# A change to a kernel

A Trainium2 kernel in raw Bass. Each change is traced through the code before it is run; then its result is given, and at the end why.

## The inputs

From the reference program:

~~~python
kernel_name = 'mk_metaformer_d2_conv_nhwc256_r2_6b2faf'
~~~

The reference program's inputs, by name, type and shape:

~~~text
x: float32 [1, 64, 128, 128]
L0_conv_z: float32 [1, 128, 128, 64]
L0_conv_mask: float32 [1, 64, 128]
L0_conv_ln_s_w: float32 [128]
L0_conv_ln_s_b: float32 [128]
L0_conv_ln_z_w: float32 [64]
L0_conv_ln_z_b: float32 [64]
L0_conv_w_z: float32 [64, 8]
L0_conv_w_q: float32 [128, 256]
L0_conv_w_k: float32 [128, 256]
L0_conv_w_v: float32 [128, 256]
L0_conv_w_g: float32 [128, 256]
L0_conv_b_g: float32 [256]
L0_conv_w_o: float32 [256, 128]
L0_conv_b_o: float32 [128]
L0_ffn_W_gat: float32 [128, 16]
L0_ffn_att_src: float32 [4, 4]
L0_ffn_att_dst: float32 [4, 4]
L0_ffn_b_gat: float32 [16]
L0_ffn_ln_gamma: float32 [16]
L0_ffn_ln_beta: float32 [16]
L0_ffn_W1: float32 [4, 128, 256]
L0_ffn_b1: float32 [4, 256]
L0_ffn_W2: float32 [4, 256, 128]
L0_ffn_b2: float32 [4, 128]
L0_ffn_edge_index: int32 [2, 524288]
L1_conv_Wqk: float32 [128, 1024]
L1_conv_bqk: float32 [1024]
L1_conv_Wv: float32 [128, 512]
L1_conv_bv: float32 [512]
L1_conv_Wproj: float32 [512, 128]
L1_conv_bproj: float32 [128]
L1_ffn_router_w: float32 [8, 128]
L1_ffn_w1: float32 [8, 128, 128]
L1_ffn_b1: float32 [8, 128]
L1_ffn_w2: float32 [8, 128, 128]
L1_ffn_b2: float32 [8, 128]
~~~

## The kernel

This version passes the check below. Parts that the changes do not touch are left out, as marked.

~~~python
import math
from contextlib import ExitStack
import numpy as np
import concourse.bass as bass
from concourse import mybir
F32 = mybir.dt.float32
BF16 = mybir.dt.bfloat16
I32 = mybir.dt.int32
ALU = mybir.AluOpType
ACT = mybir.ActivationFunctionType
AX = mybir.AxisListType
ds = bass.ds
P = 128
F, T, C = 64, 128, 128
TOKENS = F * T
TILES = TOKENS // P
HEADS, DH = 8, 32
HD = HEADS * DH
# ... lines 19 to 21 left out
BANK = 512
GROUP = BANK // P
# ... lines 24 to 41 left out
class Chain:
    def __init__(self, engine, semaphore):
        self.engine, self.semaphore, self.steps = engine, semaphore, 0
    def __call__(self, instruction):
        self.steps += 1
        instruction.then_inc(self.semaphore, 1)
        self.engine.wait_ge(self.semaphore, self.steps)
def identity(nc, pool, tile, made, first):
    pool.memset(tile, 0.0).then_inc(made, 1)
    pool.wait_ge(made, first + 1)
# ... lines 52 to 65 left out
    link(nc.vector.scalar_tensor_tensor(out=spread, in0=spread, scalar=0.25, in1=spread,
                                        op0=ALU.mult, op1=ALU.mult))
    link(nc.vector.tensor_tensor(tmp, b[:, :, 2], b[:, :, 5], ALU.add))
    link(nc.vector.scalar_tensor_tensor(out=spread, in0=tmp, scalar=1.0 / C, in1=spread,
                                        op0=ALU.mult, op1=ALU.add))
def pair_bias(nc, sem, sb, A, X, PB, ident, mean, rstd):
    with ExitStack() as ctx:
        local = lambda n, s, d=F32: ctx.enter_context(nc.sbuf_tensor("sb_" + n, s, d))
# ... lines 74 to 81 left out
        pbc = local("pbc", [P, HEADS])
        tmp = local("stat_tmp", [P, 2, TILES])
        ptr = [ctx.enter_context(nc.psum_tensor(f"z_ptr{k}", [P, BANK], F32)) for k in range(2)]
        pzb = ctx.enter_context(nc.psum_tensor("pzb", [P, BANK], F32))
        pzb2 = ctx.enter_context(nc.psum_tensor("pzb2", [P, BANK], F32))
        pcc = ctx.enter_context(nc.psum_tensor("pcc", [P, BANK], F32))
        z_in, x_in, w_in = sem("z_in"), sem("x_in"), sem("zw_in")
# ... lines 89 to 95 left out
        X2 = X[:, :, :].rearrange("p s c -> p (s c)")
# ... lines 97 to 99 left out
        def _(sp):
            sp.dma_start(z[:, :], A["z"][0].rearrange("q k c -> q (k c)")).then_inc(z_in, 16)
            sp.wait_ge(wz_zero, 1)
            for k in range(2):
                sp.dma_start(wz[k * CZ:(k + 1) * CZ, k, :], A["w_z"]).then_inc(w_in, 16)
                sp.dma_start(wzr[k * CZ:(k + 1) * CZ, 0:1], A["ln_z_w"].unsqueeze(1)).then_inc(w_in, 16)
            sp.dma_start(wzr[0:CZ, 1:2], A["ln_z_b"].unsqueeze(1)).then_inc(w_in, 16)
            sp.wait_ge(z_in, 16)
            sp.wait_ge(w_in, 80)
        @block.scalar
        def _(act):
            act.dma_start(X[:, :, :], A["x"][0].rearrange("s r c -> r s c")).then_inc(x_in, 16)
# ... lines 112 to 125 left out
        def _(v):
# ... lines 127 to 130 left out
            nc.vector.tensor_tensor(zz, zz, zs[:, 0, :].unsqueeze(2).to_broadcast([P, T, CZ]),
                                    ALU.subtract).then_inc(zn, 1)
            v.wait_ge(x_in, 16)
            layer_statistics(nc, v, link, X2, bn, mean, rstd, tmp[:, 0, :])
            link(nc.vector.tensor_scalar(tmp[:, 1, :], rstd, EPS_C, None, ALU.add))
            v.sem_inc(x_var, 1)
            v.wait_ge(x_root, 1)
            link(nc.vector.reciprocal(tmp[:, 0, :], tmp[:, 0, :]))
            link(nc.vector.tensor_tensor(tmp[:, 1, :], tmp[:, 0, :], tmp[:, 0, :], ALU.mult))
            link(nc.vector.tensor_tensor(tmp[:, 1, :], tmp[:, 1, :], rstd, ALU.mult))
            link(nc.vector.tensor_copy(rstd, tmp[:, 0, :]))
# ... lines 142 to 144 left out
            link(nc.vector.reciprocal(tmp[:, 0, :], tmp[:, 0, :]))
            link(nc.vector.tensor_tensor(rstd, rstd, tmp[:, 0, :], ALU.mult))
            v.wait_ge(z_sq, 1)
            link(nc.vector.tensor_reduce(zs[:, 1, :], sqz, AX.X, ALU.add))
# ... lines 149 to 152 left out
            link(nc.vector.reciprocal(zs[:, 3, :], zs[:, 2, :]))
            nc.vector.tensor_tensor(zz, zz, zs[:, 3, :].unsqueeze(2).to_broadcast([P, T, CZ]),
                                    ALU.mult).then_inc(zn, 1)
            v.wait_ge(w_in, 80)
# ... lines 157 to 159 left out
            v.wait_ge(const_mm, 1)
            link(nc.vector.tensor_copy(pbc[:, :], pcc[:, 0:HEADS]))
            nc.vector.tensor_scalar(wz[:, :, :], wz[:, :, :], wzr[:, 0:1], None, ALU.mult)\
                .then_inc(w_scaled, 1)
            for g in range(T * CZ // (GROUP * P)):
                v.wait_ge(ztd, g + 1)
                if g >= 2:
                    v.wait_ge(zmm, g - 1)
                nc.vector.tensor_copy(ztr[:, g % 2, :], ptr[g % 2][:, :]).then_inc(zev, 1)
# ... lines 169 to 179 stand in the diff
            pe.wait_ge(w_in, 80)
            nc.tensor.matmul(pcc[:, 0:HEADS], b_bc[:, :], wz[0:CZ, 0, :], start=True, stop=True)\
                .then_inc(const_mm, 1)
            pe.wait_ge(id_made, 2)
            pe.wait_ge(w_scaled, 2)
            pe.wait_ge(zn, 3)
            n_groups = T * CZ // (GROUP * P)
            def turn(g):
                if g >= 2:
                    pe.wait_ge(zev, g - 1)
                for j in range(GROUP):
                    c = (g * GROUP + j) * P
                    last = nc.tensor.transpose(ptr[g % 2][:, j * P:(j + 1) * P], z[:, c:c + P], ident[:, :])
                last.then_inc(ztd, 1)
            def project(g):
                pe.wait_ge(zev, g + 1)
                for j in range(GROUP):
                    pair = g * GROUP + j
                    bank, col = (pzb, pair) if pair < 32 else (pzb2, pair - 32)
                    last = nc.tensor.matmul(bank[:, col * 16:col * 16 + 16],
                                            ztr[:, g % 2, j * P:(j + 1) * P],
                                            wz[:, :, :].rearrange("p a h -> p (a h)"), start=True, stop=True)
                last.then_inc(zmm, 1)
            turn(0)
            for g in range(1, n_groups):
# ... lines 205 to 261 stand in the diff
            def bias(s, u):
                nc.gpsimd.tensor_tensor(
                    BM[:, u, :, :], PB[:, :, :],
                    MB[:, ds(s * T, T)].unsqueeze(1).to_broadcast([P, HEADS, T]), ALU.add).then_inc(bias_made, 1)
            bias(0, 0)
            bias(1, 1)
            with pool.Fori(0, F // 2 - 1) as it:
                for u in range(2):
                    pool.wait_ge(logit_made, it * 2 + u + 1)
                    bias(it * 2 + u + 2, u)
# ... lines 272 to 452 stand in the diff
        SRC, DST = local("src", [P, ECOLS], I32), local("dst", [P, ECOLS], I32)
        TMP = local("key_tmp", [P, ECOLS], I32)
        CNT = local("counts", [P, 2 * BLOCKS])
        CNA = local("counts_max", [P, 2 * BLOCKS])
        PASS = local("passes", [P, 2, BLOCKS + 1], I32)
        M8, JOIN = local("max8", [P, SLOT]), local("join", [P, 1])
        iota_i = local("iota_i", [P, P], I32)
        LOHI = local("cl_lohi", [P, 2, 2 * SLOT], I32)
        OL, OH = local("onehot_lo", [P, 2, SLOT, P], BF16), local("onehot_hi", [P, 2, SLOT, TILES], BF16)
        pc = ctx.enter_context(nc.psum_tensor("p_count", [P, BANK], F32))
# ... lines 463 to 470 left out
        def _(sp):
            sp.dma_start(SRC[:, :], A["edge_index"][0].rearrange("(p e) -> p e", p=P)).then_inc(e_in, 16)
            sp.dma_start(DST[:, :], A["edge_index"][1].rearrange("(p e) -> p e", p=P)).then_inc(e_in, 16)
# ... lines 474 to 482 left out
        def _(v):
# ... lines 484 to 537 left out
            with v.Fori(0, nc_pairs) as i:
# ... lines 539 to 541 left out
                nc.vector.tensor_scalar(LOHI[:, 1, :], LOHI[:, 1, :], VALID >> 20, None, ALU.subtract).then_inc(decoded, 1)
# ... lines 543 to 569 left out
def turn_tokens(nc, sem, tag, ctx, X2, ident, mean, rstd, TT, W, width, OUT, eps, load_w):
    local = lambda n, s, d=F32: ctx.enter_context(nc.sbuf_tensor(f"sb_{tag}_{n}", s, d))
    pbank = lambda n: ctx.enter_context(nc.psum_tensor(f"{tag}_{n}", [P, BANK], F32))
    XN = local("xn", [P, 2, BANK])
# ... lines 574 to 578 left out
    w_in, chain, var, root = sem(tag + "_w_in"), sem(tag + "_chain"), sem(tag + "_var"), sem(tag + "_root")
    normed, turned, staged, kept = (sem(f"{tag}_{n}") for n in ("normed", "turned", "staged", "kept"))
# ... lines 581 to 583 left out
    def _(sp):
        sp.dma_start(W, load_w, allow_slow_non_contiguous=True).then_inc(w_in, 16)
        sp.wait_ge(w_in, 16)
    @block.scalar
    def _(act):
        act.wait_ge(var, 1)
        nc.scalar.activation(tmp[:, 0, :], tmp[:, 1, :], ACT.Sqrt).then_inc(root, 1)
        with act.Fori(0, GROUPS // 2) as i:
            for u in range(2):
                g = i * 2 + u
                act.wait_ge(turned, g + 1)
                nc.scalar.activation(TT[:, ds(g * BANK, BANK)], pt[u][:, :], ACT.Copy)
                act.wait_ge(mixed, i * 2)
                nc.scalar.activation(SG[:, u, :], pt[u][:, :], ACT.Copy).then_inc(staged, 1)
    @block.vector
    def _(v):
        link = Chain(v, chain)
# ... lines 601 to 609 left out
        with v.Fori(0, GROUPS // 2) as i:
            for u in range(2):
                g = i * 2 + u
                v.wait_ge(turned, i * 2)
# ... lines 614 to 621 left out
    def _(pe):
        pe.wait_ge(w_in, 16)
        with pe.Fori(0, GROUPS // 2) as i:
            for u in range(2):
# ... lines 626 to 630 left out
                last.then_inc(turned, 1)
# ... lines 632 to 639 left out
def graph_tables(nc, sem, A, H, GT, SRC_T, DST_T, LAST):
    with ExitStack() as ctx:
        local = lambda n, s, d=F32: ctx.enter_context(nc.sbuf_tensor("sb_gt_" + n, s, d))
        ATT = local("att", [P, 2, GF])
        PROD = local("prod", [P, TILES, GF])
        S, D = local("s", [P, TILES, GHEADS]), local("d", [P, TILES, GHEADS])
# ... lines 646 to 652 left out
        def _(sp):
            for k, n in enumerate(("att_src", "att_dst")):
                sp.dma_start(ATT[:, k, :], A[n].rearrange("h e -> (h e)").partition_broadcast(P)).then_inc(a_in, 16)
# ... lines 656 to 667 left out
        def _(act):
            act.wait_ge(args, 1)
            nc.scalar.activation(GT[:, :, 0:4], S[:, :, :], ACT.Exp).then_inc(exps, 1)
            nc.scalar.activation(GT[:, :, 4:8], S[:, :, :], ACT.Exp, scale=0.2).then_inc(exps, 1)
            act.wait_ge(args, 2)
            nc.scalar.activation(GT[:, :, 8:12], M[:, :, :], ACT.Exp).then_inc(exps, 1)
            nc.scalar.activation(GT[:, :, 12:16], D[:, :, :], ACT.Exp).then_inc(exps, 1)
# ... lines 675 to 702 left out
        local = lambda n, s, d=F32: ctx.enter_context(nc.sbuf_tensor("sb_ge_" + n, s, d))
# ... lines 704 to 826 left out
def graph_gates(nc, sem, A, H, GT, LAST, SUMS, CN, G):
    with ExitStack() as ctx:
        local = lambda n, s, d=F32: ctx.enter_context(nc.sbuf_tensor("sb_gg_" + n, s, d))
# ... lines 830 to 837 left out
        earlier = local("earlier", [P, 4, 4])
        SC, KEEP = local("sc", [P, TILES, 4]), local("keep", [P, TILES, 4])
# ... lines 840 to 902 left out
def run_experts(nc, sem, tag, X2, TT, G, experts, chunks, W1, b1, W2, b2, ident, store=None):
    with ExitStack() as ctx:
        local = lambda n, s, d=F32: ctx.enter_context(nc.sbuf_tensor(f"sb_{tag}_{n}", s, d))
        pbank = lambda n: ctx.enter_context(nc.psum_tensor(f"{tag}_{n}", [P, BANK], F32))
        NCH = experts * chunks
        YB = experts * C // BANK
# ... lines 909 to 916 left out
        NY = 4
        PY = [pbank(f"py{k}") for k in range(NY)]
        PB2, PG = pbank("pb2"), pbank("pg")
        w_in, zero, hidden, up_done = (sem(f"{tag}_{n}") for n in ("w_in", "zero", "hidden", "up_done"))
# ... lines 921 to 956 left out
        def _(pe):
# ... lines 958 to 962 left out
            def down(g, u, k):
                for b in range(YB):
                    n = (g * GROUP + k) * YB + b
                    pe.wait_ge(term, 4 * n + 4)
                    bank = PY[(k * YB + b) % NY]
# ... lines 968 to 984 left out
            def turn(g, u, more):
                pe.wait_ge(hidden, (g + 1) * NCH + 2)
                for c in range(NCH):
                    if more:
                        up(g + 1, c)
                    if c % 2 == 1:
                        if c // 2 < GROUP:
                            down(g, u, c // 2)
                biases(g, u)
# ... lines 994 to 999 left out
        def _(v):
            v.wait_ge(w_in, 16 * n_w)
            def group(g, u):
# ... lines 1003 to 1006 left out
                for k in range(GROUP):
                    xs = X2[:, ds((g * GROUP + k) * C, C)]
# ... lines 1009 to 1027 left out
def mix_weights(nc, sem, A, X, XN, XN_D, X_D, ident, mean, rstd, WT, U, CB):
    with ExitStack() as ctx:
        local = lambda n, s, d=F32: ctx.enter_context(nc.sbuf_tensor("sb_mw_" + n, s, d))
# ... lines 1031 to 1044 left out
        w_in, chain, var, root, normed = (sem("mw_" + n) for n in ("in", "chain", "var", "root", "normed"))
        x_stored, n_stored, unit_set = sem("x_stored"), sem("n_stored"), sem("unit_set")
        m_done, m_out, rows_in, xm_turned, xmt_out = (sem("mw_" + n) for n in ("m_done", "m_out", "rows_in", "xm_turned", "xmt_out"))
        qk_done, qk_out, sc_done, shifted, exped, prob, wt_done = (sem("mw_" + n) for n in ("qk_done", "qk_out", "sc_done", "shifted", "exped", "prob", "wt_done"))
# ... lines 1049 to 1051 left out
        X2 = X[:, :, :].rearrange("p s c -> p (s c)")
# ... lines 1053 to 1055 left out
        def _(sp):
            sp.dma_start(X_D.rearrange("f t c -> t f c"), X[:, :, :]).then_inc(x_stored, 16)
            sp.wait_ge(x_stored, 16)
            for k in range(NORM):
                sp.wait_ge(normed, (k + 1) * part // 4)
                sp.dma_start(XN_D[k * part:(k + 1) * part].rearrange("f t c -> t f c"),
                             XN[:, k * part * C:(k + 1) * part * C].rearrange("p (f c) -> p f c", c=C)).then_inc(n_stored, 16)
# ... lines 1063 to 1066 left out
            sp.dma_start(XM[:, :], ROW_M[0, :].rearrange("(f c) -> f c", c=C).unsqueeze(0) if False else ROW_M[0:1, :]).then_inc(rows_in, 16)
# ... lines 1068 to 1071 left out
        def _(act):
            for dst, src in ((WQK[:, :, :, :].rearrange("c h d k -> c (h d k)"), A["Wqk"]),
# ... lines 1074 to 1076 left out
                act.dma_start(dst, src, allow_slow_non_contiguous=True).then_inc(w_in, 16)
            act.wait_ge(var, 1)
            nc.scalar.activation(tmp[:, 0, :], tmp[:, 1, :], ACT.Sqrt).then_inc(root, 1)
            for g in range(F // GROUP):
                act.wait_ge(m_done, g + 1)
                nc.scalar.activation(ROW_M[:, g * BANK:(g + 1) * BANK], pm[g % 2][0:1, :], ACT.Copy).then_inc(m_out, 1)
            act.wait_ge(shifted, 1)
            nc.scalar.activation(SCO[:, :, :], SCO[:, :, :], ACT.Exp).then_inc(exped, 1)
            act.wait_ge(w_in, 96)
        @block.vector
        def _(v):
            link = Chain(v, chain)
            nc.vector.memset(unit[:, :], 1.0 / T).then_inc(unit_set, 1)
            v.wait_ge(w_in, 96)
# ... lines 1091 to 1109 left out
            v.wait_ge(qk_done, 1)
# ... lines 1111 to 1114 left out
            last.then_inc(qk_out, 1)
# ... lines 1116 to 1128 left out
        def _(pe):
            pe.wait_ge(unit_set, 1)
            pe.wait_ge(w_in, 96)
# ... lines 1132 to 1140 left out
            for g in range(F // GROUP):
# ... lines 1142 to 1144 left out
                nc.tensor.matmul(pm[g % 2][0:1, :], unit[:, :], XN[:, g * BANK:(g + 1) * BANK], start=True, stop=True).then_inc(m_done, 1)
            pe.wait_ge(rows_in, 16)
            pe.wait_ge(wvt_out, 2)
            nc.tensor.transpose(pv[:, 0:F], XM[:, :], ident[0:F, 0:F]).then_inc(xm_turned, 1)
# ... lines 1149 to 1152 left out
            last.then_inc(qk_done, 1)
            pe.wait_ge(qk_out, 1)
# ... lines 1155 to 1161 left out
def mix_rows(nc, sem, X, XN_D, ident, WT, U, CB):
    TG = 8
    N = T // TG
    with ExitStack() as ctx:
        local = lambda n, s, d=F32: ctx.enter_context(nc.sbuf_tensor("sb_mr_" + n, s, d))
# ... lines 1167 to 1171 left out
        py, pt = [pbank(f"py{k}") for k in range(2)], [pbank(f"pt{k}") for k in range(2)]
# ... lines 1173 to 1175 left out
        X2 = X[:, :, :].rearrange("p s c -> p (s c)")
        XF = XN_D.rearrange("f t c -> f (t c)")
        @block.sync
        def _(sp):
            with sp.Fori(0, N // 2) as i:
                for u in range(2):
                    g = i * 2 + u
                    sp.wait_ge(z_done, i * 2)
                    sp.dma_start(XG[:, u, :, :].rearrange("f t c -> f (t c)"), XF[:, ds(g * TG * C, TG * C)]).then_inc(loaded[u], 16)
# ... lines 1185 to 1188 left out
        def _(act):
            with act.Fori(0, N // 2) as i:
                for u in range(2):
# ... lines 1192 to 1199 left out
                    nc.scalar.activation(YT[:, u, :], py[u][:, :], ACT.Identity, bias=CB[:, :]).then_inc(y_out, 1)
# ... lines 1201 to 1214 left out
        def _(pe):
# ... lines 1216 to 1223 left out
            def project(g, u):
                pe.wait_ge(za_out, g + 1)
                pe.wait_ge(zv_out, g + 1)
                pe.wait_ge(y_out, u * 0 + g - 1 if isinstance(g, int) and g >= 2 else 0)
                for h in range(LH):
                    last = nc.tensor.matmul(py[u][:, :], U[:, h, :], ZT[:, u, h, :], start=(h == 0), stop=(h == LH - 1))
                last.then_inc(y_done, 1)
            def turn(g, u):
                pe.wait_ge(y_out, g + 1)
                pe.wait_ge(added, g)
                for k in range(GROUP):
                    last = nc.tensor.transpose(pt[u][:, k * P:(k + 1) * P], YT[:, u, k * P:(k + 1) * P], ident[:, :])
                last.then_inc(t_done, 1)
# ... lines 1237 to 1249 left out
def route_gates(nc, sem, X, LG, mean, rstd, G):
    E = EXPERTS1
    with ExitStack() as ctx:
        local = lambda n, s, d=F32: ctx.enter_context(nc.sbuf_tensor("sb_rg_" + n, s, d))
        t1, t2 = local("t1", [P, TILES * E * E]), local("t2", [P, TILES * E * E])
        earlier = local("earlier", [P, E, E])
        KEEP, st, scale, shift = local("keep", [P, TILES, E]), local("st", [P, 2, TILES]), local("scale", [P, TILES]), local("shift", [P, TILES])
        made, chain, shifted, exped = (sem("rg_" + n) for n in ("made", "chain", "shifted", "exped"))
        block = ctx.enter_context(nc.Block())
        X2 = X[:, :, :].rearrange("p s c -> p (s c)")
# ... lines 1260 to 1263 left out
        def _(act):
            act.wait_ge(shifted, 1)
            nc.scalar.activation(LG[:, :, :], LG[:, :, :], ACT.Exp).then_inc(exped, 1)
        @block.vector
        def _(v):
# ... lines 1269 to 1275 left out
            with v.Fori(0, TILES // 8) as i:
                for k in range(8):
                    t = i * 8 + k
                    xs = X2[:, ds(t * C, C)]
# ... lines 1280 to 1286 left out
            link(nc.vector.tensor_tensor(LG[:, :, :], LG[:, :, :], KEEP[:, :, :], ALU.mult))
            link(nc.vector.tensor_reduce(st[:, 0, :], LG[:, :, :], AX.X, ALU.add))
            link(nc.vector.tensor_scalar(st[:, 0, :], st[:, 0, :], 1e-12, None, ALU.max))
            link(nc.vector.reciprocal(st[:, 1, :], st[:, 0, :]))
            link(nc.vector.tensor_tensor(G[:, :, :], LG[:, :, :], wide(1), ALU.mult))
def metaformer(nc, A, out):
    with ExitStack() as ctx:
        sem = lambda n: nc.alloc_semaphore(n)
        sb = lambda n, s, d=F32: ctx.enter_context(nc.sbuf_tensor("sb_" + n, s, d))
        part = lambda prefix: {n[len(prefix):]: a for n, a in A.items() if n.startswith(prefix)}
        c0, f0, c1, f1 = (part(p) for p in ("L0_conv_", "L0_ffn_", "L1_conv_", "L1_ffn_"))
        c0["x"] = A["x"]
        X = sb("X", [P, TILES, C])
        ident = sb("ident", [P, P])
        st = sb("st", [P, 2, TILES])
        mean, rstd = st[:, 0, :], st[:, 1, :]
        X2 = X[:, :, :].rearrange("p s c -> p (s c)")
        SRC_T = nc.dram_tensor("source_rows", [TOKENS, ROW], F32).ap()
        DST_T = nc.dram_tensor("target_rows", [TOKENS, 2 * GHEADS], F32).ap()
        XN_D = nc.dram_tensor("normed_rows", [F, T, C], F32).ap()
        X_D = nc.dram_tensor("x_rows", [F, T, C], F32).ap()
        CN = sb("CN", [P, TILES])
        n_pass = sb("n_pass", [P, 2, 1], I32)
        TT = sb("TT", [P, TOKENS])
        G0, LAST, SUMS, Wg = sb("G0", [P, TILES, EXPERTS0]), sb("LAST", [P, ROW]), sb("SUMS", [P, TILES, PART]), sb("Wg", [C, GF])
        H, GT = sb("H", [P, TILES, GF]), sb("GT", [P, TILES, GF])
        WT, U, CB = sb("WT", [F, LH * F]), sb("U", [C, LH, C]), sb("CB", [C, 1])
        Wr, LG, G1 = sb("Wr", [C, EXPERTS1]), sb("LG", [P, TILES, EXPERTS1]), sb("G1", [P, TILES, EXPERTS1])
        with ExitStack() as c_keys:
            KG = c_keys.enter_context(nc.sbuf_tensor("sb_KG", [P, KCOLS], F32))
            with nc.cleanup_on_exit():
                with ExitStack() as c_clamped:
                    KC = c_clamped.enter_context(nc.sbuf_tensor("sb_KC", [P, KCOLS], F32))
                    compact_edges(nc, sem, f0, KG, KC, CN, n_pass, None)
# ... lines 1321 to 1327 stand in the diff
            graph_edges(nc, sem, KG, SRC_T, DST_T, n_pass[0:1, 0, 0:1], SUMS)
        graph_gates(nc, sem, f0, H, GT, LAST, SUMS, CN, G0)
        run_experts(nc, sem, "x0", X2, TT, G0, EXPERTS0, HID0 // P, f0["W1"], f0["b1"], f0["W2"], f0["b2"], ident)
        mix_weights(nc, sem, c1, X, TT, XN_D, X_D, ident, mean, rstd, WT, U, CB)
        mix_rows(nc, sem, X, XN_D, ident, WT, U, CB)
        with ExitStack() as c:
            turn_tokens(nc, sem, "t1", c, X2, ident, mean, rstd, TT, Wr[:, :], EXPERTS1, LG, EPS_T,
                        f1["router_w"].rearrange("e c -> c e"))
        route_gates(nc, sem, X, LG, mean, rstd, G1)
        out_v = out[0].rearrange("f (j a) c -> a f j c", a=2)
        quarter = TILES // 4
        def store(sp, k, stored):
            for a in range(2):
                sp.dma_start(out_v[a, :, k * quarter:(k + 1) * quarter, :],
                             X[a * F:(a + 1) * F, k * quarter:(k + 1) * quarter, :]).then_inc(stored, 16)
            return 2
        run_experts(nc, sem, "x1", X2, TT, G1, EXPERTS1, 1, f1["w1"], f1["b1"], f1["w2"], f1["b2"], ident, store)
def kernel(**inputs):
# ... lines 1346 to 1350 left out
    arrays, A = {}, {}
    for name, a in inputs.items():
        a = _np.ascontiguousarray(a)
        arrays[f"in_{name}"] = a
        A[name] = nc.dram_tensor(f"in_{name}", a.shape, _mybir.dt.from_np(a.dtype), kind="ExternalInput").ap()
    out = nc.dram_tensor("out", (1, F, T, C), F32, kind="ExternalOutput").ap()
    metaformer(nc, A, out)
    r = _run(nc, [arrays], core_ids=[0])
    return r.results[0]["out"]
~~~

## The check

Each version is built for the chip and then run in the instruction-level simulator with its race detector on. The run must end, and the outputs must be finite and agree with the reference within bounds. A version can fail by a data race, a semaphore race, a deadlock, NaN or inf, wrong values, a read of memory that it has not written, or a refusal by the build. The simulator fills memory that was never written with NaN and refuses most reads of bytes that still belong to an earlier tile. The race detector takes semaphore waits and drains, with what follows from them, as order. Queue order serves between TensorE's matmuls and transposes, except in the row-tile case below; on another engine it does not order a compute instruction's write after an earlier compute instruction's read, whatever the distance. It also counts as data races, when nothing orders them, two engines on one PSUM bank and 32-partition quadrant, reads included; two matmuls from different row tiles of one tiling mode into one bank and quadrant; and two Pool instructions in which different Q7 cores both read or both write the same 16 partitions, the cores being counted from each operand's start partition. A wait on an engine's compute instruction covers its earlier compute instructions. Most reads of SBUF or PSUM bytes last written under another tensor's name are refused, padding included.

## Change 1, to the kernel above

~~~diff
--- before.py
+++ after.py
@@ -169,11 +169,9 @@
             v.wait_ge(zmm, T * CZ // (GROUP * P))
             half = T // 2
             for n, bank in enumerate((pzb, pzb2)):
-                for j in range(2):
-                    link(nc.vector.tensor_tensor(
-                        PB[:, :, n * half:(n + 1) * half].rearrange("p (r j) k -> p r j k", j=2)[:, :, j, :],
-                        bank[:, :].rearrange("p (k j r) -> p j r k", j=2, r=4)[:, j, :, :],
-                        pbc[:, j * 4:(j + 1) * 4].unsqueeze(2).to_broadcast([P, 4, half]), ALU.add))
+                link(nc.vector.tensor_tensor(
+                    PB[:, :, n * half:(n + 1) * half], bank[:, :].rearrange("p (k h) -> p h k", h=HEADS),
+                    pbc[:, :].unsqueeze(2).to_broadcast([P, HEADS, half]), ALU.add))
         @block.tensor
         def _(pe):
             pe.wait_ge(w_scaled, 1)
@@ -205,57 +203,70 @@
                 turn(g)
                 project(g - 1)
             project(n_groups - 1)
-def row_attention(nc, sem, sb, A, X, PB, ident, mean, rstd):
+def after(engine, semaphore, n):
+    if not isinstance(n, int) or n > 0:
+        engine.wait_ge(semaphore, n)
+def row_attention(nc, sem, A, X, PB, ident, mean, rstd):
     with ExitStack() as ctx:
         local = lambda n, s, d=F32: ctx.enter_context(nc.sbuf_tensor("sb_" + n, s, d))
         bank = lambda n, s=(P, BANK): ctx.enter_context(nc.psum_tensor(n, list(s), F32))
+        QUAD = P // DH
         MB = local("mask_bias", [P, F * T])
         BM = local("bias", [P, 2, HEADS, T])
-        wq, wk = local("wq", [C, HD]), local("wk", [C, HD])
-        wvg = local("wvg", [C, 2 * HD])
+        wq, wk, wv, wg = (local(n, [C, HD]) for n in ("wq", "wk", "wv", "wg"))
         wo = local("wo", [P, 2, C])
         lnw, lnb = local("lnw", [C, 1]), local("lnb", [C, 1])
         ones = local("ones", [1, P])
-        bg, bo = local("bg", [1, HD]), local("bo", [1, C])
+        bg, bo = local("bg", [P, 2]), local("bo", [1, C])
         XN = local("xn", [P, C])
         SNT = local("snT", [C, T])
-        QT, KT = local("qT", [P, 2, T]), local("kT", [P, 2, T])
-        V, TH = local("v", [T, 2, HD]), local("gate", [T, 2, HD])
+        QT = local("qT", [P, 2, T])
+        KT = local("kT", [P, 2, QUAD, T])
+        V, TH = local("v", [T, 2, HD]), local("gateT", [P, 2, 2, T])
         LG = local("logits", [T, HEADS, T])
         PR = local("probs", [T, 2, HEADS, T])
         NM = local("neg_max", [T, HEADS])
         SM, RI = local("row_sum", [T, 2, HEADS]), local("inv_sum", [T, HEADS])
         PT = local("probsT", [T, HEADS, T])
-        OG, OGT = local("gated", [T, HD]), local("gatedT", [P, 2, T])
-        L = bank("p_logits", (P, 4, BANK))
-        TA, TB_ = bank("p_ta"), bank("p_tb")
-        PROJ, MISC = bank("p_proj"), bank("p_misc")
-        w_in, m_in, ones_set = sem("att_w_in"), sem("mask_in"), sem("ones_set")
-        mb_made = sem("mask_bias_made")
-        bias_made = sem("bias_made")
+        OG, OGT = local("heads_out", [T, HD]), local("gatedT", [P, 2, T])
+        L = bank("p_logits", (P, 2, BANK))
+        TA, TB = bank("p_turned_a"), bank("p_turned_b")
+        PROJ, PRV, TURN, O = bank("p_qk"), bank("p_vg"), bank("p_xn"), bank("p_out")
+        w_in, m_in, ones_set, kt_zero, bg_half = sem("att_w_in"), sem("mask_in"), sem("ones_set"), sem("kt_zero"), sem("bg_half")
+        mb_made, bias_made = sem("mask_bias_made"), sem("bias_made")
         xn_made, xn_turned, sn_made = sem("xn_made"), sem("xn_turned"), sem("sn_made")
-        qk_done, qk_out = sem("qk_done"), sem("qk_out")
-        vg_done, v_out = sem("vg_done"), sem("v_out")
-        score_done, logit_made, max_made, exp_done = sem("score_done"), sem("logit_made"), sem("max_made"), sem("exp_done")
+        qk_done, qk_out_a, qk_out_v = sem("qk_done"), sem("qk_out_a"), sem("qk_out_v")
+        vg_done, v_out, th_out = sem("vg_done"), sem("v_out"), sem("th_out")
+        score_done, logit_made, max_made, exp_a, exp_b = sem("score_done"), sem("logit_made"), sem("max_made"), sem("exp_a"), sem("exp_b")
         ta_done, tb_done, ta_out, tb_out = sem("ta_done"), sem("tb_done"), sem("ta_out"), sem("tb_out")
-        pv_done, inv_made, og_raw, og_made = sem("pv_done"), sem("inv_made"), sem("og_raw"), sem("og_made")
-        og_turned, ogt_out, out_done, x_added = sem("og_turned"), sem("ogt_out"), sem("out_done"), sem("x_added")
+        pv_done, inv_made, og_made = sem("pv_done"), sem("inv_made"), sem("og_made")
+        og_turned, ogt_made, out_done, x_added = sem("og_turned"), sem("ogt_made"), sem("out_done"), sem("x_added")
         block = ctx.enter_context(nc.Block())
         X2 = X[:, :, :].rearrange("p s c -> p (s c)")
         N_W = 10
+        real = lambda s: not isinstance(s, int) or 0 <= s < F
+        def turns(engine, turn):
+            for s in (-2, -1, 0, 1):
+                turn(s, s % 2)
+            with engine.Fori(0, (F - 4) // 2) as i:
+                for u in range(2):
+                    turn(i * 2 + (2 + u), u)
+            for s in (F - 2, F - 1, F, F + 1):
+                turn(s, s % 2)
         @block.sync
         def _(sp):
             sp.dma_start(MB[:, :], A["mask"][0].rearrange("s k -> (s k)").partition_broadcast(P)).then_inc(m_in, 16)
-            for dst, src in ((wq[:, :], A["w_q"]), (wk[:, :], A["w_k"]), (wvg[:, 0:HD], A["w_v"]),
-                             (wvg[:, HD:2 * HD], A["w_g"]),
+            for dst, src in ((wq[:, :], A["w_q"]), (wk[:, :], A["w_k"]), (wv[:, :], A["w_v"]), (wg[:, :], A["w_g"]),
                              (wo[:, :, :], A["w_o"].rearrange("(a p) c -> p a c", a=2)),
                              (lnw[:, :], A["ln_s_w"].unsqueeze(1)), (lnb[:, :], A["ln_s_b"].unsqueeze(1)),
-                             (bg[:, :], A["b_g"].unsqueeze(0)), (bo[:, :], A["b_o"].unsqueeze(0))):
+                             (bg[:, 0:1], A["b_g"][0:P].unsqueeze(1)), (bg[:, 1:2], A["b_g"][P:HD].unsqueeze(1)),
+                             (bo[:, :], A["b_o"].unsqueeze(0))):
                 sp.dma_start(dst, src).then_inc(w_in, 16)
-            sp.wait_ge(w_in, 16 * 9)
+            sp.wait_ge(w_in, 16 * N_W)
             sp.wait_ge(m_in, 16)
         @block.gpsimd
         def _(pool):
+            pool.memset(KT[:, :, :, :], 0.0).then_inc(kt_zero, 1)
             pool.wait_ge(m_in, 16)
             pool.tensor_scalar(MB[:, :], MB[:, :], 1.0, INF, ALU.subtract, ALU.mult).then_inc(mb_made, 1)
             pool.wait_ge(mb_made, 1)
@@ -272,181 +283,169 @@
         @block.vector
         def _(v):
             nc.vector.memset(ones[:, :], 1.0).then_inc(ones_set, 1)
-            v.wait_ge(w_in, 16 * 9)
-            def normalise(s):
-                nc.vector.tensor_scalar(XN[:, :], X2[:, ds(s * C, C)], mean[:, ds(s, 1)], rstd[:, ds(s, 1)],
-                                        ALU.subtract, ALU.mult).then_inc(xn_made, 1)
-            def scale_shift(s):
-                v.wait_ge(xn_turned, s + 1)
-                nc.vector.tensor_scalar(SNT[:, :], MISC[:, 0:T], lnw[:, :], lnb[:, :],
-                                        ALU.mult, ALU.add).then_inc(sn_made, 1)
-            def logits(s, u):
-                v.wait_ge(score_done, s + 1)
-                v.wait_ge(bias_made, s + 1)
-                nc.vector.scalar_tensor_tensor(
-                    out=LG[:, :, :].rearrange("p (r j) k -> p r (j k)", j=2),
-                    in0=L[:, :, 0:2 * T], scalar=1.0 / math.sqrt(DH),
-                    in1=BM[:, u, :, :].rearrange("p (r j) k -> p r (j k)", j=2),
-                    op0=ALU.mult, op1=ALU.add).then_inc(logit_made, 1)
-                v.wait_ge(logit_made, s + 1)
-                nc.vector.tensor_reduce(NM[:, :], LG[:, :, :], AX.X, ALU.max, negate=True).then_inc(max_made, 1)
-            def finish(s, u, first=False):
-                v.wait_ge(exp_done, s + 1)
-                nc.vector.reciprocal(RI[:, :], SM[:, u, :]).then_inc(inv_made, 1)
-                v.wait_ge(tb_done, s + 1)
-                nc.vector.tensor_copy(PT[:, 4:8, :], TB_[:, :].rearrange("p (h k) -> p h k", k=T)).then_inc(tb_out, 1)
-                v.wait_ge(pv_done, s + 1)
-                v.wait_ge(v_out, s + 1)
-                nc.vector.scalar_tensor_tensor(out=OG[:, :], in0=TH[:, u, :], scalar=1.0, in1=MISC[:, 0:HD],
-                                               op0=ALU.add, op1=ALU.mult).then_inc(og_raw, 1)
-                v.wait_ge(og_raw, s + 1)
-                v.wait_ge(inv_made, s + 1)
-                nc.vector.scalar_tensor_tensor(
-                    out=OG[:, :].rearrange("p (h d) -> p h d", d=DH), in0=OG[:, :].rearrange("p (h d) -> p h d", d=DH),
-                    scalar=0.5, in1=RI[:, :].unsqueeze(2).to_broadcast([P, HEADS, DH]),
-                    op0=ALU.mult, op1=ALU.mult).then_inc(og_made, 1)
-                v.wait_ge(og_turned, s + 1)
-                nc.vector.tensor_copy(OGT[:, :, :], MISC[:, 0:HD].rearrange("p (a q) -> p a q", a=2)).then_inc(ogt_out, 1)
-                v.wait_ge(out_done, s + 1)
-                xs = X2[:, ds(s * C, C)]
-                nc.vector.tensor_tensor(xs, MISC[:, 0:C], xs, ALU.add).then_inc(x_added, 1)
-            normalise(0)
-            scale_shift(0)
-            logits(0, 0)
-            v.wait_ge(xn_turned, 1)
-            normalise(1)
-            scale_shift(1)
-            with v.Fori(0, F // 2 - 1) as it:
-                for u in range(2):
-                    s = it * 2 + 1 + u
-                    logits(s, (1 + u) % 2)
-                    finish(s - 1, u)
-                    v.wait_ge(xn_turned, s + 1)
-                    normalise(s + 1)
-                    scale_shift(s + 1)
-            logits(F - 1, 1)
-            finish(F - 2, 0)
-            finish(F - 1, 1)
+            v.wait_ge(w_in, 16 * N_W)
+            v.wait_ge(kt_zero, 1)
+            nc.vector.tensor_scalar(bg[:, :], bg[:, :], 0.5, None, ALU.mult).then_inc(bg_half, 1)
+            def turn(s, u):
+                if real(s + 2):
+                    after(v, xn_turned, s + 2)
+                    nc.vector.tensor_scalar(XN[:, :], X2[:, ds((s + 2) * C, C)], mean[:, ds(s + 2, 1)], rstd[:, ds(s + 2, 1)],
+                                            ALU.subtract, ALU.mult).then_inc(xn_made, 1)
+                if real(s):
+                    after(v, score_done, s + 1)
+                    after(v, bias_made, s + 1)
+                    after(v, exp_b, s)
+                    nc.vector.scalar_tensor_tensor(
+                        out=LG[:, :, :].rearrange("p (j r) k -> p j (r k)", j=2),
+                        in0=L[:, :, :], scalar=1.0 / math.sqrt(DH),
+                        in1=BM[:, u, :, :].rearrange("p (j r) k -> p j (r k)", j=2),
+                        op0=ALU.mult, op1=ALU.add).then_inc(logit_made, 1)
+                if real(s - 2):
+                    after(v, out_done, s - 1)
+                    xs = X2[:, ds((s - 2) * C, C)]
+                    nc.vector.tensor_tensor(xs, O[:, 0:C], xs, ALU.add).then_inc(x_added, 1)
+                if real(s):
+                    after(v, logit_made, s + 1)
+                    nc.vector.tensor_reduce(NM[:, :], LG[:, :, :], AX.X, ALU.max, negate=True).then_inc(max_made, 1)
+                if real(s - 1):
+                    after(v, tb_done, s)
+                    after(v, pv_done, s - 1)
+                    nc.vector.tensor_copy(PT[:, 4:8, :], TB[:, :].rearrange("p (h k) -> p h k", k=T)).then_inc(tb_out, 1)
+                if real(s + 1):
+                    after(v, qk_done, s + 2)
+                    for r in (2, 3):
+                        rows = slice(r * DH, (r + 1) * DH)
+                        last = nc.vector.tensor_copy(KT[rows, :, r, :], PROJ[rows, HD:2 * HD].rearrange("p (j k) -> p j k", j=2))
+                    last.then_inc(qk_out_v, 1)
+                if real(s - 1):
+                    after(v, exp_b, s)
+                    after(v, og_made, s - 1)
+                    nc.vector.reciprocal(RI[:, :], SM[:, 1 - u, :]).then_inc(inv_made, 1)
+                    after(v, inv_made, s)
+                    after(v, pv_done, s)
+                    after(v, og_turned, s - 1)
+                    nc.vector.scalar_tensor_tensor(
+                        out=OG[:, :].rearrange("p (h d) -> p h d", d=DH), in0=O[:, 0:HD].rearrange("p (h d) -> p h d", d=DH),
+                        scalar=0.5, in1=RI[:, :].unsqueeze(2).to_broadcast([P, HEADS, DH]),
+                        op0=ALU.mult, op1=ALU.mult).then_inc(og_made, 1)
+                if real(s + 2):
+                    after(v, xn_turned, s + 3)
+                    nc.vector.tensor_scalar(SNT[:, :], TURN[:, 0:T], lnw[:, :], lnb[:, :],
+                                            ALU.mult, ALU.add).then_inc(sn_made, 1)
+                if real(s - 1):
+                    after(v, og_turned, s)
+                    after(v, th_out, s)
+                    after(v, out_done, s - 1)
+                    nc.vector.scalar_tensor_tensor(out=OGT[:, :, :], in0=TH[:, 1 - u, :, :], scalar=1.0,
+                                                   in1=TA[:, 0:HD].rearrange("p (a q) -> p a q", a=2),
+                                                   op0=ALU.add, op1=ALU.mult).then_inc(ogt_made, 1)
+            turns(v, turn)
         @block.scalar
         def _(act):
-            def projections(s, u):
-                act.wait_ge(qk_done, s + 1)
-                nc.scalar.activation(QT[:, :, :], PROJ[:, 0:HD].rearrange("p (a q) -> p a q", a=2), ACT.Copy)
-                nc.scalar.activation(KT[:, :, :], PROJ[:, HD:2 * HD].rearrange("p (a q) -> p a q", a=2), ACT.Copy)\
-                    .then_inc(qk_out, 1)
-                act.wait_ge(vg_done, s + 1)
-                nc.scalar.activation(V[:, u, :], PROJ[:, 0:HD], ACT.Copy)
-                nc.scalar.activation(TH[:, u, :], PROJ[:, HD:2 * HD], ACT.Tanh, scale=0.5).then_inc(v_out, 1)
-            def softmax(s, u):
-                act.wait_ge(max_made, s + 1)
-                if not (isinstance(s, int) and s < 2):
-                    act.wait_ge(tb_done, s - 1)
-                    act.wait_ge(inv_made, s - 1)
-                for r in range(4):
-                    for j in range(2):
-                        last = nc.scalar.activation(PR[:, u, 2 * r + j, :], LG[:, 2 * r + j, :], ACT.Exp,
-                                                    bias=NM[:, 2 * r + j:2 * r + j + 1],
-                                                    accum_out=SM[:, u, r + 4 * j:r + 4 * j + 1])
-                last.then_inc(exp_done, 1)
-            def turned(s):
-                act.wait_ge(ta_done, s + 1)
-                nc.scalar.activation(PT[:, 0:4, :], TA[:, :].rearrange("p (h k) -> p h k", k=T), ACT.Copy).then_inc(ta_out, 1)
-            projections(0, 0)
-            softmax(0, 0)
-            projections(1, 1)
-            with act.Fori(0, F // 2 - 1) as it:
-                for u in range(2):
-                    s = it * 2 + 1 + u
-                    turned(s - 1)
-                    act.wait_ge(pv_done, s)
-                    act.wait_ge(og_raw, s)
-                    softmax(s, (1 + u) % 2)
-                    projections(s + 1, u)
-            turned(F - 2)
-            softmax(F - 1, 1)
-            turned(F - 1)
+            act.wait_ge(w_in, 16 * N_W)
+            act.wait_ge(kt_zero, 1)
+            act.wait_ge(bg_half, 1)
+            def softmax(s, u, first):
+                for h in range(first, first + 4):
+                    last = nc.scalar.activation(PR[:, u, h, :], LG[:, h, :], ACT.Exp, bias=NM[:, h:h + 1],
+                                                accum_out=SM[:, u, h:h + 1])
+                return last
+            def turn(s, u):
+                if real(s - 1):
+                    after(act, ta_done, s)
+                    after(act, pv_done, s - 1)
+                    nc.scalar.activation(PT[:, 0:4, :], TA[:, :].rearrange("p (h k) -> p h k", k=T), ACT.Copy).then_inc(ta_out, 1)
+                if real(s):
+                    after(act, max_made, s + 1)
+                    after(act, tb_done, s - 1)
+                    after(act, inv_made, s - 1)
+                    softmax(s, u, 0).then_inc(exp_a, 1)
+                if real(s + 1):
+                    after(act, qk_done, s + 2)
+                    after(act, score_done, s + 1)
+                    nc.scalar.activation(QT[:, :, :], PROJ[:, 0:HD].rearrange("p (a q) -> p a q", a=2), ACT.Copy)
+                    for r in (0, 1):
+                        rows = slice(r * DH, (r + 1) * DH)
+                        last = nc.scalar.activation(KT[rows, :, r, :], PROJ[rows, HD:2 * HD].rearrange("p (j k) -> p j k", j=2), ACT.Copy)
+                    last.then_inc(qk_out_a, 1)
+                if real(s):
+                    softmax(s, u, 4).then_inc(exp_b, 1)
+                if real(s + 1):
+                    after(act, vg_done, s + 2)
+                    after(act, pv_done, s)
+                    nc.scalar.activation(V[:, 1 - u, :], PRV[:, 0:HD], ACT.Copy).then_inc(v_out, 1)
+                    after(act, ogt_made, s)
+                    for a in range(2):
+                        last = nc.scalar.activation(TH[:, 1 - u, a, :], PRV[:, HD + a * T:HD + (a + 1) * T], ACT.Tanh,
+                                                    scale=0.5, bias=bg[:, a:a + 1])
+                    last.then_inc(th_out, 1)
+            turns(act, turn)
         @block.tensor
         def _(pe):
-            pe.wait_ge(w_in, 16 * 9)
+            pe.wait_ge(w_in, 16 * N_W)
             pe.wait_ge(ones_set, 1)
-            def project(s, before):
-                pe.wait_ge(xn_made, s + 1)
-                if before is not None:
-                    pe.wait_ge(x_added, before)
-                nc.tensor.transpose(MISC[:, 0:T], XN[:, :], ident[:, :]).then_inc(xn_turned, 1)
-                pe.wait_ge(sn_made, s + 1)
-                if not (isinstance(s, int) and s == 0):
-                    pe.wait_ge(v_out, s)
-                for a in range(2):
-                    nc.tensor.matmul(PROJ[:, a * T:(a + 1) * T], wq[:, a * P:(a + 1) * P], SNT[:, :], start=True, stop=True)
-                for a in range(2):
-                    last = nc.tensor.matmul(PROJ[:, (2 + a) * T:(3 + a) * T], wk[:, a * P:(a + 1) * P], SNT[:, :],
-                                            start=True, stop=True)
-                last.then_inc(qk_done, 1)
-            def project_vg(s):
-                pe.wait_ge(qk_out, s + 1)
-                nc.tensor.matmul(PROJ[:, :], SNT[:, :], wvg[:, :], start=True, stop=False)
-                nc.tensor.matmul(PROJ[:, HD:2 * HD], ones[:, :], bg[:, :], start=False, stop=True).then_inc(vg_done, 1)
-            def score(s):
-                pe.wait_ge(qk_out, s + 1)
-                if not (isinstance(s, int) and s == 0):
-                    pe.wait_ge(logit_made, s)
-                for j in range(2):
-                    for r in range(4):
-                        rows = slice(r * DH, (r + 1) * DH)
-                        last = nc.tensor.matmul(L[:, r, j * T:(j + 1) * T], QT[rows, j, :], KT[rows, j, :],
-                                                start=True, stop=True, tile_position=(r * DH, 0))
-                last.then_inc(score_done, 1)
             def turn(s, u):
-                pe.wait_ge(exp_done, s + 1)
-                for h in range(4):
-                    last = nc.tensor.transpose(TA[:, h * T:(h + 1) * T], PR[:, u, h, :], ident[:, :])
-                last.then_inc(ta_done, 1)
-                for h in range(4):
-                    last = nc.tensor.transpose(TB_[:, h * T:(h + 1) * T], PR[:, u, 4 + h, :], ident[:, :])
-                last.then_inc(tb_done, 1)
-            def attend(s, u):
-                pe.wait_ge(ta_out, s + 1)
-                pe.wait_ge(v_out, s + 1)
-                for slot in range(8):
-                    if slot == 4:
-                        pe.wait_ge(tb_out, s + 1)
-                    h = slot // 2 + 4 * (slot % 2)
-                    last = nc.tensor.matmul(MISC[:, h * DH:(h + 1) * DH], PT[:, slot, :], V[:, u, h * DH:(h + 1) * DH],
-                                            start=True, stop=True)
-                last.then_inc(pv_done, 1)
-            def project_out(s):
-                pe.wait_ge(og_made, s + 1)
-                for a in range(2):
-                    last = nc.tensor.transpose(MISC[:, a * T:(a + 1) * T], OG[:, a * P:(a + 1) * P], ident[:, :])
-                last.then_inc(og_turned, 1)
-                pe.wait_ge(ogt_out, s + 1)
-                for a in range(2):
-                    nc.tensor.matmul(MISC[:, 0:C], OGT[:, a, :], wo[:, a, :], start=(a == 0), stop=False)
-                nc.tensor.matmul(MISC[:, 0:C], ones[:, :], bo[:, :], start=False, stop=True).then_inc(out_done, 1)
-            project(0, None)
-            project_vg(0)
-            score(0)
-            pe.wait_ge(sn_made, 1)
-            project(1, None)
-            project_vg(1)
-            with pe.Fori(0, F // 2 - 1) as it:
-                for u in range(2):
-                    s = it * 2 + 1 + u
-                    score(s)
-                    turn(s - 1, u)
-                    attend(s - 1, u)
-                    project_out(s - 1)
-                    project(s + 1, s)
-                    project_vg(s + 1)
-            score(F - 1)
-            turn(F - 2, 0)
-            attend(F - 2, 0)
-            project_out(F - 2)
-            pe.wait_ge(x_added, F - 1)
-            turn(F - 1, 1)
-            attend(F - 1, 1)
-            project_out(F - 1)
+                if real(s):
+                    after(pe, qk_out_a, s + 1)
+                    after(pe, qk_out_v, s + 1)
+                    after(pe, logit_made, s)
+                    for j in range(2):
+                        last = nc.tensor.matmul(L[:, j, :], QT[:, j, :], KT[:, j, :, :].rearrange("p r k -> p (r k)"),
+                                                start=True, stop=True)
+                    last.then_inc(score_done, 1)
+                if real(s - 2):
+                    after(pe, ogt_made, s - 1)
+                    for a in range(2):
+                        nc.tensor.matmul(O[:, 0:C], OGT[:, a, :], wo[:, a, :], start=(a == 0), stop=False)
+                    nc.tensor.matmul(O[:, 0:C], ones[:, :], bo[:, :], start=False, stop=True).then_inc(out_done, 1)
+                if real(s - 1):
+                    after(pe, exp_a, s)
+                    after(pe, ogt_made, s - 1)
+                    for h in range(4):
+                        last = nc.tensor.transpose(TA[:, h * T:(h + 1) * T], PR[:, 1 - u, h, :], ident[:, :])
+                    last.then_inc(ta_done, 1)
+                    after(pe, exp_b, s)
+                    after(pe, tb_out, s - 1)
+                    for h in range(4):
+                        last = nc.tensor.transpose(TB[:, h * T:(h + 1) * T], PR[:, 1 - u, 4 + h, :], ident[:, :])
+                    last.then_inc(tb_done, 1)
+                if real(s + 1):
+                    after(pe, sn_made, s + 2)
+                    after(pe, qk_out_a, s + 1)
+                    after(pe, qk_out_v, s + 1)
+                    for k, w in enumerate((wq, wk)):
+                        for a in range(2):
+                            col = (k * 2 + a) * T
+                            last = nc.tensor.matmul(PROJ[:, col:col + T], w[:, a * P:(a + 1) * P], SNT[:, :], start=True, stop=True)
+                    last.then_inc(qk_done, 1)
+                if real(s - 1):
+                    after(pe, ta_out, s)
+                    after(pe, v_out, s)
+                    after(pe, x_added, s - 2)
+                    after(pe, og_made, s - 1)
+                    for h in range(8):
+                        if h == 4:
+                            after(pe, tb_out, s)
+                        last = nc.tensor.matmul(O[:, h * DH:(h + 1) * DH], PT[:, h, :], V[:, 1 - u, h * DH:(h + 1) * DH],
+                                                start=True, stop=True)
+                    last.then_inc(pv_done, 1)
+                if real(s + 1):
+                    after(pe, th_out, s + 1)
+                    nc.tensor.matmul(PRV[:, 0:HD], SNT[:, :], wv[:, :], start=True, stop=True)
+                    for a in range(2):
+                        last = nc.tensor.matmul(PRV[:, HD + a * T:HD + (a + 1) * T], wg[:, a * P:(a + 1) * P], SNT[:, :],
+                                                start=True, stop=True)
+                    last.then_inc(vg_done, 1)
+                if real(s + 2):
+                    after(pe, xn_made, s + 3)
+                    after(pe, sn_made, s + 2)
+                    nc.tensor.transpose(TURN[:, 0:T], XN[:, :], ident[:, :]).then_inc(xn_turned, 1)
+                if real(s - 1):
+                    after(pe, og_made, s)
+                    for a in range(2):
+                        last = nc.tensor.transpose(TA[:, a * T:(a + 1) * T], OG[:, a * P:(a + 1) * P], ident[:, :])
+                    last.then_inc(og_turned, 1)
+            turns(pe, turn)
 def compact_edges(nc, sem, A, KG, KC, CN, n_general, n_clamped):
     with ExitStack() as ctx:
         local = lambda n, s, d=F32: ctx.enter_context(nc.sbuf_tensor("sb_" + n, s, d))
@@ -1321,7 +1320,7 @@
                 with ExitStack() as c_pair:
                     PB = c_pair.enter_context(nc.sbuf_tensor("sb_PB", [P, HEADS, T], F32))
                     pair_bias(nc, sem, sb, c0, X, PB, ident, mean, rstd)
-                    row_attention(nc, sem, sb, c0, X, PB, ident, mean, rstd)
+                    row_attention(nc, sem, c0, X, PB, ident, mean, rstd)
             with ExitStack() as c:
                 turn_tokens(nc, sem, "t0", c, X2, ident, mean, rstd, TT, Wg[:, :], GF, H, EPS_T, f0["W_gat"])
             graph_tables(nc, sem, f0, H, GT, SRC_T, DST_T, LAST)
~~~

### Trace

**Step 1. The hunks.**
- Hunk 1, end of `pair_bias`: one add per bank replaces two. It reads `pzb`/`pzb2` and `pbc` and writes PB, so the head axis of PB becomes plain h.
- Hunk 2, `row_attention` set-up: it drops the argument `sb`. KT becomes [P,2,4,T], `wvg` splits into `wv` and `wg`, `bg` becomes [P,2], and TH becomes [T,2,2,T]. PSUM is now L (2 banks), TA, TB, PROJ, PRV, TURN and O. New semaphores are `kt_zero`, `bg_half`, `qk_out_a`, `qk_out_v`, `th_out`, `exp_a`, `exp_b` and `ogt_made`. `turns` runs s = -2..65. Pool zeroes KT.
- Hunk 3: the vector, scalar and tensor programs are rewritten as `turn(s, u)` with guards `real(...)`.
- Hunk 4: the call drops `sb`.

**Step 2. Head order.** `project` in `pair_bias` writes 16 columns per pair, two keys by eight heads, so a bank is (k h) with 64 keys. `"p (k h) -> p h k"` gives [P,8,64], matching `PB[:, :, n * half:(n + 1) * half]`. Downstream, `L[:, j, :]` contracts `QT[:, j, :]` with KT, whose only non-zero block for r sits on partitions 32r..32r+31. Column r*128+k is therefore head 4j+r. LG is viewed as `(j r)`, and PR, SM and PT all use h directly. The order agrees from end to end.

**Step 3. Capacity and operands.** PSUM: 2+1+1+1+1+1+1 = 8 banks, exactly full. SBUF: KT grows by 3 KiB and `bg` shrinks by about 1 KiB. The total needs constants that are left out (KCOLS, GF), so no sum is formed. `wz`, `wzr` and `pcc` are untouched. The DMA list has ten entries and `N_W = 10`, so 160 is the full count. Each VectorE instruction has at most one PSUM tensor: `TA` with `TH`, `O` with `RI`, `L` with `BM`. The score matmul streams 512 columns into one bank. Nothing here is refused.

**Step 4. First reads.** `kt_zero` is awaited by both writers of KT, and PE reads KT only after `qk_out_a` and `qk_out_v`, so the zeros are covered. `bg` is halved after `w_in` reaches 160, and ScalarE waits for `bg_half`. tanh(0.5x + 0.5b), plus one, times 0.5 is the sigmoid, with the 0.5 applied to OG. The values are right if the order is.

**Step 5. Can it deadlock?** Turn -2: XN row 0, transpose into TURN, SNT row 0. Turn -1: PE makes PROJ for row 0 (`sn_made` 1), ScalarE and VectorE copy it, PE makes PRV, then TURN for row 1. Turn 0: score 0, logits 0, max 0, exp 0, with PROJ row 1 after `qk_out_a`/`qk_out_v` 1. Turn 1: TA and TB after `exp_a`/`exp_b` 1; VectorE copies TB; attend waits `ta_out` 1 and `tb_out` 1; OG needs `pv_done` 1; PE turns OG on `og_made` 1; VectorE forms OGT. ScalarE's wait for `ogt_made` 1 comes last in its turn. Each wait points to work already issued earlier in the other program. A middle trip s = 30 repeats this, and at s = 64 and 65 the guards leave only the remaining rows. No cycle appears.

**Step 6. PROJ, read by two engines.** For s = -1, ScalarE runs, after `qk_done` ≥ 1, `nc.scalar.activation(QT[:, :, :], PROJ[:, 0:HD]...)`, which covers all four quadrants of the bank. VectorE runs, also after `qk_done` ≥ 1, `nc.vector.tensor_copy(KT[rows, :, r, :], PROJ[rows, HD:2 * HD]...)` for r = 2, 3, which covers quadrants 2 and 3 of the same bank.

Does anything order the pair? VectorE's waits before the copy in turn s are `xn_turned` s+2, `score_done` s+1, `bias_made` s+1, `exp_b` s, `out_done` s-1, `logit_made` s+1, `tb_done` s, `pv_done` s-1 and `qk_done` s+2. None follows ScalarE's QT read of turn s, because `exp_b` s belongs to turn s-1. ScalarE's waits before QT are `ta_done`, `pv_done`, `max_made` s+1, `tb_done`, `inv_made`, `qk_done` s+2 and `score_done`. The VectorE one nearest, `max_made` s+1, is issued before the KT copy in the same turn. No edge exists in either direction.

The Trainium skill's PSUM page says a bank and quadrant touched by two engines at once raises a collision, ScalarE read with VectorE read included, even at disjoint columns. The check counts the same. This race stands on the first trip, s = -1, and recurs each turn up to s = 62.

**Step 7. O between the output projection and the next attend.** In turn s PE writes row s-2 into `O[:, 0:C]` and increments `out_done` to s-1. VectorE then reads it in `nc.vector.tensor_tensor(xs, O[:, 0:C], xs, ALU.add).then_inc(x_added, 1)`, which brings `x_added` to s-1. Later in the same PE turn, attend writes `O[:, h * DH:(h + 1) * DH]` behind `after(pe, x_added, s - 2)`.

At s = 2: the projection of row 0 gives `out_done` 1; the add gives `x_added` 1; attend of row 1 waits only for `x_added` ≥ 0. At s = 30: the add of row 28 brings the count to 29, and the wait asks for 28.

Could another wait cover it? `og_made` s-1, `sn_made` s+2, `qk_out_v` s+1 and `ogt_made` s-1 are all VectorE work of turn s-1. `ta_out` s comes from ScalarE's first instruction in turn s, ahead of its `max_made` wait. Only `tb_out` s lies after the add, and it is awaited at `if h == 4`. Heads 0..3 therefore write columns 0..127, the very columns being added, with no order against the read. A second race, on the same bytes.

**Step 8. Remaining places.** TA: row s-1 probabilities wait for `ogt_made` s-1, and the OG turns come after PE has waited for `ta_out` s. TB waits for `tb_out` s-1. PRV waits for `th_out` s+1, whose ScalarE increment follows the V read, and a wait on an engine's compute instruction covers its earlier compute instructions. SNT is rewritten after `xn_turned` s+3, which PE issues after the PRV matmuls. PE's TURN write waits for `sn_made` s+2. LG is rewritten after `exp_b` s, and L after `logit_made` s. V waits for `pv_done` s, and TH for `ogt_made` s. These hold.

**Step 9. Weighing.** Two unordered pairs are visible. The PROJ bank is read by ScalarE and VectorE in shared quadrants from s = -1, and O is overwritten by attend's first four heads while VectorE may still be adding from s = 2. The PROJ pair is met first and exists on every schedule, since no semaphore path joins the two. The O pair could also spoil values, but the detector should report before the outputs are compared. The build shows nothing to refuse and the programs should run without deadlock, so the forecast is a data race.

Verdict before the run: it fails with a data race (chance of passing: 5 in 100).

### Result

The version failed with a data race.

~~~text
PsumBankConflict: PSUM bank conflict (core 0): Activation READ(p_qk) and the earlier DVE READ(p_qk) both use PSUM bank 4, partitions 64-95, and nothing orders them: the earlier instruction is DVE instruction #971 and engine Activation is only synchronized with DVE instructions through #969.
Prior Instruction I-1044 : DVE TensorCopy wait:S[qk_done]>=1 out=[dt.float32@sb_kT_set+65792:[[1024, 32], [512, 2], [1, 128]]] in=[dt.float32@p_qk_set+33024:[[512, 32], [1, 256]]] 
Current Instruction I-1277 : ACT Activation wait:S[qk_done]>=1 out=[dt.float32@sb_qT_set:[[256, 128], [1, 256]]] in=[dt.float32@p_qk_set:[[512, 128], [1, 256]], 0, 1, 0] func=ActivationFunctionType.Copy 
~~~

## Trying a fix

Step 6 found it: DVE #971 is VectorE's KT copy from `p_qk`, partitions 64-95; Activation's QT read (I-1277) is ordered only through #969. VectorE must wait for `qk_out_a` s+2, which covers ScalarE's reads of `PROJ`. Step 7's O overwrite needs `x_added` s-1.

~~~diff
--- before.py
+++ after.py
@@ -314,4 +314,5 @@
                 if real(s + 1):
                     after(v, qk_done, s + 2)
+                    after(v, qk_out_a, s + 2)
                     for r in (2, 3):
                         rows = slice(r * DH, (r + 1) * DH)
@@ -422,5 +423,5 @@
                     after(pe, ta_out, s)
                     after(pe, v_out, s)
-                    after(pe, x_added, s - 2)
+                    after(pe, x_added, s - 1)
                     after(pe, og_made, s - 1)
                     for h in range(8):
~~~

`qk_out_a` reaches s+2 only after ScalarE has read `PROJ` in turn s, so VectorE's copies follow. ScalarE needs `max_made` s+1, which VectorE issues before the new wait, so no cycle forms. `x_added` s-1 is raised after `out_done` s-1, which PE issues before attend; row 63 asks for 63 and gets it. Storage is unchanged. The remaining risk is a pair that the first fault hid, or values. Chance of passing: 88 in 100.

The patched version passed the check.

The run confirms that the two waits together satisfy the check, with no deadlock; neither was tested alone, and the patched version was not run on a chip. The patch cures both races. It gives up the overlap of the two engines' `PROJ` copies and of attend's first heads with the add. "VectorE must wait" is too strong: ScalarE waiting for `qk_out_v` s+2 before the `QT` read, or separate banks for Q and K, would also separate the readers. For separate banks, room would first have to be found, since step 3 counts all eight banks as taken.

## Why change 1 failed

The deciding rule, in the check and on the Trainium skill's PSUM page, is one bank and one quadrant, reads included; disjoint columns do not help. In the kernel before change 1, ScalarE alone copied both Q and K out of `PROJ`. For `O` the same rule holds: TensorE's write must be ordered after VectorE's read of that bank and quadrant, whichever columns each touches. Before change 1, the PE wait on `x_added` at the next use of `MISC` asked for the full count.

A chip would be harmed where the reads overlap: the Trainium skill reports `PSUM_COLLISION` and mostly wrong data for a ScalarE read against a VectorE read. This kernel on a chip: not run.

The trace in hindsight. Step 6 decided it. Step 7's second race also recounts: at s = 2 the add brings `x_added` to 1, while attend asks for 0 and only `tb_out` at h = 4 comes after the add. The message does not reach that pair, so its failure is not run; the patched version closes it.

One slip, in step 1: "TH becomes [T,2,2,T]"; the code gives `[P, 2, 2, T]`, equal only because P and T are both 128. The failing run got past the build, which settles step 3's unformed space sum. The patched version ran to its end with one more wait than step 5 considered, which bears out that step's absence of deadlock.

To carry over. When the evacuation of one PSUM bank is split between ScalarE and VectorE, compare the quadrants each reads: a common wait on the producing matmul does not order the two readers, and disjoint columns do not separate them.
